# A change to a kernel

A Trainium2 kernel in Tile. Each change is traced through the code before it is run; then its result is given, and at the end why.

## The inputs

From the reference program:

~~~python
kernel_name = 'mk_conv_preact_d4_conv_nhwc128_8b66a7'
~~~

The reference program's inputs, by name, type and shape:

~~~text
x: float32 [4, 128, 128, 128]
L0_conv_w_off: float32 [72, 128]
L0_conv_b_off: float32 [72]
L0_conv_w_def: float32 [128, 128, 3, 3]
L1_conv_W: float32 [9, 128, 128]
L2_conv_Wself: float32 [128, 128]
L2_conv_Wm: float32 [128, 128]
L2_conv_Wk: float32 [128, 128]
L3_conv_norm_g: float32 [128]
L3_conv_norm_b: float32 [128]
L3_conv_left_w: float32 [128, 128]
L3_conv_left_b: float32 [128]
L3_conv_right_w: float32 [128, 128]
L3_conv_right_b: float32 [128]
L3_conv_lgate_w: float32 [128, 128]
L3_conv_lgate_b: float32 [128]
L3_conv_rgate_w: float32 [128, 128]
L3_conv_rgate_b: float32 [128]
L3_conv_ogate_w: float32 [128, 128]
L3_conv_ogate_b: float32 [128]
L3_conv_onorm_g: float32 [128]
L3_conv_onorm_b: float32 [128]
L3_conv_to_out_w: float32 [128, 128]
L3_conv_to_out_b: float32 [128]
~~~

## The kernel

This version passes the check below. Parts that the changes do not touch are left out, as marked.

~~~python
from contextlib import ExitStack
from functools import partial
from itertools import chain
import concourse.bass as bass
import concourse.tile as tile
from concourse import mybir
from concourse.masks import make_identity
from concourse._compat import with_exitstack
F32 = mybir.dt.float32
I32 = mybir.dt.int32
BF16 = mybir.dt.bfloat16
AF = mybir.ActivationFunctionType
ALU = mybir.AluOpType
AX = mybir.AxisListType
PSUM = bass.MemoryType.PSUM
DRAM = bass.MemoryType.DRAM
P = 128
B = 4
S = 128
NG = 4
NK = 9
NL = NK * NG
CG = P // NG
GS = 4
NGN = P // GS
PADW = S + 2
GN_EPS = 1e-5
LN_EPS = 1e-5
TAPS = 9
NQ = 4
DQ = P // NQ
RY, RX = 3, 4
# ... lines 33 to 44 stand in the diff
    c = Consts()
    c.ident = pool.tile([P, P], F32, name="ident")
    make_identity(nc, c.ident)
    c.ones = pool.tile([P, P], F32, name="ones")
    nc.vector.memset(c.ones, 1.0)
    c.mean = pool.tile([P, P], F32, name="mean")
    nc.vector.memset(c.mean, 1.0 / P)
# ... lines 52 to 56 left out
    nc.gpsimd.affine_select(
        out=gview, in_=gview, pattern=[[-GS, NGN], [0, GS]], compare_op=ALU.is_ge,
        fill=0.0, base=0, channel_multiplier=1,
    )
    nc.gpsimd.affine_select(
        out=gview, in_=gview, pattern=[[GS, NGN], [0, GS]], compare_op=ALU.is_ge,
        fill=0.0, base=GS - 1, channel_multiplier=-1,
# ... lines 64 to 67 left out
def scale_shift(nc, c, pool, mean, var, tag):
    std = pool.tile([P, 1], F32, name=f"std_{tag}")
    nc.scalar.activation(std, var, AF.Sqrt, bias=c.eps)
# ... lines 71 to 73 left out
    nc.vector.tensor_scalar(t, mean, s, -1.0, ALU.mult, ALU.mult)
    return std, s, t
def gn_free(nc, c, work, keep, psum, stats, tag):
# ... lines 77 to 85 left out
    nc.vector.tensor_tensor(d, mcol, mean_bc, ALU.subtract)
    nc.vector.tensor_tensor(d, d, d, ALU.mult)
    nc.vector.tensor_tensor(d, d, mv[:, :, 1], ALU.add)
    wide = work.tile([P, 2, NGN, GS], F32, name="gf_wide")
    nc.vector.tensor_copy(wide[:, 0], mcol.unsqueeze(2).to_broadcast([P, NGN, GS]))
    nc.vector.tensor_copy(wide[:, 1], d.unsqueeze(2).to_broadcast([P, NGN, GS]))
# ... lines 92 to 100 left out
def gn_part(nc, c, work, keep, psum, stats, tag):
# ... lines 102 to 108 left out
    nc.vector.tensor_tensor(d, mv[:, 0:1], mean, ALU.subtract)
    nc.vector.tensor_tensor(d, d, d, ALU.mult)
# ... lines 111 to 116 left out
def gn_steps(nc, c, work, keep, psum, stats, tag, got):
# ... lines 118 to 130 left out
    nc.vector.tensor_tensor(d, mcol, mean_bc, ALU.subtract)
    nc.vector.tensor_tensor(d, d, d, ALU.mult)
    nc.vector.tensor_tensor(d, d, mv[:, :, 1], ALU.add)
    wide = work.tile([P, 2, NGN, GS], F32, name="gf_wide")
    nc.vector.tensor_copy(wide[:, 0], mcol.unsqueeze(2).to_broadcast([P, NGN, GS]))
    nc.vector.tensor_copy(wide[:, 1], d.unsqueeze(2).to_broadcast([P, NGN, GS]))
# ... lines 137 to 142 left out
        )
    yield
    mvp = work.tile([P, 2], F32, name="gf_mvp")
    nc.vector.tensor_copy(mvp, col)
    yield
    got.extend(scale_shift(nc, c, keep, mvp[:, 0:1], mvp[:, 1:2], tag))
    yield
# ... lines 150 to 156 stand in the diff
        ps_g = ctx.enter_context(tc.tile_pool(name="l0ps_g", bufs=1, space=PSUM))
        ps_t = ctx.enter_context(tc.tile_pool(name="l0ps_t", bufs=2, space=PSUM))
        ps_v = ctx.enter_context(tc.tile_pool(name="l0ps_v", bufs=2, space=PSUM))
        ps_c = ctx.enter_context(tc.tile_pool(name="l0ps_c", bufs=1, space=PSUM))
        woff = wp.tile([P, 2 * NL], F32, name="woff")
# ... lines 162 to 176 stand in the diff
            nc.vector.memset(mask, 1.0)
            nc.gpsimd.affine_select(
                out=mask, in_=mask, pattern=[[1, LANES]], compare_op=ALU.is_ge,
                fill=0.0, base=0, channel_multiplier=-NS,
            )
            nc.gpsimd.affine_select(
# ... lines 183 to 240 stand in the diff
                nc.scalar.dma_start(
                    t[0:NXB, 0:2].rearrange("x r s c -> x (r s c)"), zrow
                )
# ... lines 244 to 263 stand in the diff
        three = ctx.enter_context(tc.tile_pool(name="l0three", bufs=3))
# ... lines 265 to 271 stand in the diff
            for r in range(S // RC):
                for h in range(2):
                    xc = one.tile([P, RC, S // 2], F32, name="xhalf")
                    nc.sync.dma_start(
                        xc, x[b, :, r * RC : (r + 1) * RC, h * S // 2 : (h + 1) * S // 2]
                    )
                    for _ in range(4):
# ... lines 279 to 285 left out
        def count_at_once(b, stats):
            for r in range(S // RC):
                xc = three.tile([P, RC, S], F32, name="xc", tag="v")
                nc.sync.dma_start(xc, x[b, :, r * RC : (r + 1) * RC, :])
                for g in range(NGN):
                    nc.vector.bn_stats(stats[:, g, r, :], xc[:, :, g * GS : (g + 1) * GS])
        def scales_of(b, stats):
            got = []
            yield from gn_steps(nc, c, one, keep, ps_g, stats, "x", got)
            _, s, t = got
            across = ps_g.tile([2 * NL, 2, P], F32, name="st_ps", tag="gn_ps")
            for i, v in enumerate((s, t)):
                diag = one.tile([P, P], F32, name=f"diag_{i}")
                nc.vector.tensor_scalar(diag, c.ident, v, None, ALU.mult)
                nc.tensor.matmul(
                    across[:, i], lhsT=c.ones[:, 0 : 2 * NL], rhs=diag, start=True, stop=True
                )
            yield
            st = keep.tile([2 * NL, 2, P], F32, name="st")
            nc.vector.tensor_copy(st, across)
            koff = keep.tile([2 * NL, S], F32, name="koff")
            nc.vector.tensor_scalar(koff, st[:, 1], wsum, boff, ALU.mult, ALU.add)
# ... lines 308 to 348 stand in the diff
                yield
                off = one.tile([2 * NL, RO, S], F32, name="off")
                nc.vector.tensor_tensor(
                    off, po, st[:, 0].unsqueeze(1).to_broadcast([2 * NL, RO, S]), ALU.mult
                )
                nc.gpsimd.tensor_tensor(
# ... lines 355 to 369 stand in the diff
                            ranges[:, i, n : n + 1], flat, AX.X, (ALU.max, ALU.min)[i]
                        )
# ... lines 372 to 408 stand in the diff
            for g in range(NG):
                nc.sync.dma_start(
                    t[g * NS : (g + 1) * NS, :, g * CG : (g + 1) * CG],
                    tabs[b][0:NXB, RY * SX * j : RY * SX * j + NS, g * CG : (g + 1) * CG].rearrange(
                        "x l c -> l x c"
# ... lines 414 to 446 stand in the diff
                    start=True, stop=True,
                )
            return vp
# ... lines 450 to 464 stand in the diff
        def finish(b, y0, y1, pc, xr, stats):
            y = y0
            while y < y1:
                r = y % RC
                if r == 0:
                    chunk[b] = two.tile([P, RC, S], F32, name="x1c")
                n = min(RC - r, y1 - y)
                nc.vector.scalar_tensor_tensor(
                    chunk[b][:, r : r + n, :], pc[:, y - y0 : y - y0 + n, :], 0.0,
# ... lines 474 to 476 left out
                if y % RC == 0:
                    to_count.extend(
                        (stats[:, g, y // RC - 1, :], chunk[b][:, :, g * GS : (g + 1) * GS])
                        for g in range(NGN)
                    )
                    nc.sync.dma_start(x1[b, :, y - RC : y, :], chunk[b])
        def count(n):
            for _ in range(min(n, len(to_count))):
                nc.vector.bn_stats(*to_count.pop(0))
        def convolved(b, y0, y1, terms, stats, first, each):
            n = y1 - y0
            xr = one.tile([P, RY, S], F32, name="xres")
            nc.sync.dma_start(xr[:, 0:n], x[b, :, y0:y1, :])
            pc = ps_c.tile([P, RY, S], F32, name="conv_ps")
            todo = [(term, kx) for term in terms for kx in range(3)]
            for m, ((ky, at, v, k0, r0, r1), kx) in enumerate(todo):
# ... lines 493 to 499 stand in the diff
            yield
            finish(b, y0, y1, pc, xr, stats)
        def terms_of(j, before, now):
            if j == 0:
                return 0, 1, [(2, 0, now, 6, 2, 3), (1, 0, now, 3, 1, 2), (0, 0, now, 0, 0, 1)]
            return RY * j - 2, RY * j + 1, [
                (0, 0, before, 0, 1, 3), (1, 0, before, 3, 2, 3),
                (0, 2, now, 0, 0, 1), (2, 0, now, 6, 0, 3), (1, 1, now, 3, 0, 2),
            ]
        blocks = [(b, j) for b in range(B) for j in range(NYB)]
        norms = [None] * B
        ready = [0] * B
        beside = {"now": None, "norms": [], "rows": 0, "count": iter(())}
# ... lines 513 to 516 left out
        def counting(b):
            stats = one.tile([P, NGN, S // RC, 6], F32, name="stats0")
            yield from count_of(b, stats)
            beside["norms"].append(scales_of(b, stats))
        def step():
            if beside["now"] is None:
                b, y0 = divmod(beside["rows"], S)
                if beside["norms"]:
# ... lines 525 to 531 stand in the diff
                next(beside["now"])
            except StopIteration:
                beside["now"] = None
# ... lines 535 to 569 stand in the diff
        for n in range(3):
            load_group(n)
        count_at_once(0, stats)
        for _ in scales_of(0, stats):
            pass
        load_row(0)
# ... lines 576 to 584 stand in the diff
            if n + 1 < len(blocks):
                pixel_tiles[n + 1] = load_pixels(*blocks[n + 1])
            pix = pixel_tiles.pop(n)
            m = ms.pop(n).rearrange("p k r c -> p (k r) c")
# ... lines 589 to 614 stand in the diff
                    next(beside["count"], None)
                elif b + 1 < B:
                    beside["count"] = counting(b + 1)
            for _ in convs:
                pass
            if j == 0:
                if b:
                    count(len(to_count))
                    beside["norms"].append(x1_norm(b - 1, stats))
                stats = one.tile([P, NGN, S // RC, 6], F32, name="stats1")
            if not end:
                convs = convolved(b, *terms_of(j, before, v), stats, 6 if j else 9, 2)
            else:
                keep_samples(*vps)
                vps = None
                ve = one.tile([P, 3, 1, PADW], F32, name="ve")
                vek = ve.rearrange("p k r c -> p (k r) c")
                for i in range(NG_X):
                    keep_samples(sample(me, pix, i, 3), vek, i, 3)
# ... lines 634 to 641 left out
        for _ in convs:
            pass
        count(len(to_count))
        beside["norms"].append(x1_norm(B - 1, stats))
        while step():
            pass
        ends = wp.tile([2 * NL, 2], F32, name="ends")
        nc.vector.tensor_reduce(ends[:, 0:1], ranges[:, 0], AX.X, ALU.max)
        nc.vector.tensor_reduce(ends[:, 1:2], ranges[:, 1], AX.X, ALU.min)
        most = wp.tile([2 * NL, 1], F32, name="most")
        nc.vector.scalar_tensor_tensor(most, ends[:, 1:2], -1.0, ends[:, 0:1], ALU.mult, ALU.max)
# ... lines 653 to 656 left out
        row = wp.tile([1, 1], F32, name="most_row")
        nc.vector.tensor_reduce(row, most_ps, AX.X, ALU.max)
        nc.vector.tensor_scalar(row, row, 1.0, None, ALU.is_gt)
        far = small.tile([1, 1], I32, name="far")
        nc.vector.tensor_copy(far, row)
        return norms, far
def deform_general(tc, c, norms, x, w_off, b_off, w_def, x1, imgs):
    nc = tc.nc
    RC = 16
    RB = 4
    YB = 8
    with ExitStack() as ctx:
        wp = ctx.enter_context(tc.tile_pool(name="l0w", bufs=1))
        keep = ctx.enter_context(tc.tile_pool(name="l0keep", bufs=2))
        one = ctx.enter_context(tc.tile_pool(name="l0one", bufs=1))
        two = ctx.enter_context(tc.tile_pool(name="l0two", bufs=2))
        three = ctx.enter_context(tc.tile_pool(name="l0three", bufs=3))
        ps_g = ctx.enter_context(tc.tile_pool(name="l0ps_g", bufs=1, space=PSUM))
        ps_i = ctx.enter_context(tc.tile_pool(name="l0ps_i", bufs=1, space=PSUM))
        ps_o = ctx.enter_context(tc.tile_pool(name="l0ps_o", bufs=1, space=PSUM))
        ps_t = ctx.enter_context(tc.tile_pool(name="l0ps_t", bufs=3, space=PSUM))
        ps_c = ctx.enter_context(tc.tile_pool(name="l0ps_c", bufs=2, space=PSUM))
        woff = wp.tile([P, 2 * NL], F32, name="woff")
        nc.scalar.dma_start(woff, w_off)
        wdef = wp.tile([P, NK, P], F32, name="wdef")
        nc.scalar.dma_start(wdef, w_def)
        base = wp.tile([P, 2, 3, 3, NG], F32, name="base")
        basei = wp.tile([P, 2, 3, 3, NG], I32, name="basei")
        nc.gpsimd.iota(
            basei[:, 0], pattern=[[1, 3], [0, 3], [0, NG]], base=0, channel_multiplier=0
        )
        nc.gpsimd.iota(
            basei[:, 1], pattern=[[0, 3], [1, 3], [0, NG]], base=0, channel_multiplier=1
        )
        nc.vector.tensor_copy(base, basei)
        base = base.rearrange("p d i j g -> p (d i j g)")
        boff = wp.tile([P, 2 * NL], F32, name="boff")
        nc.scalar.dma_start(boff, b_off.partition_broadcast(P))
        nc.vector.tensor_tensor(base, base, boff, ALU.add)
        rowi = wp.tile([P, S], I32, name="rowi")
        nc.gpsimd.iota(rowi, pattern=[[1, S]], base=0, channel_multiplier=0)
        row = wp.tile([P, S], F32, name="row")
        nc.vector.tensor_copy(row, rowi)
        groupi = wp.tile([P, NK, NG], I32, name="groupi")
        nc.gpsimd.iota(
            groupi, pattern=[[0, NK], [PADW, NG]], base=0, channel_multiplier=0
        )
        group = wp.tile([P, NK, NG], F32, name="group")
# ... lines 705 to 708 left out
        wsum = wp.tile([P, 2 * NL], F32, name="wsum")
        nc.vector.tensor_copy(wsum, wsum_ps)
        rim = wp.tile([104, 5, 3 * 2 * CG], F32, name="rim")
        nc.vector.memset(rim, 0.0)
        for img in imgs:
            edge = img.rearrange("(p r x) e -> p r (x e)", p=104, r=5)
            nc.scalar.dma_start(edge[:, :, 0 : 2 * CG], rim[:, :, 0 : 2 * CG])
            nc.scalar.dma_start(edge[:, :, (PADW * 2 - 3) * 2 * CG :], rim)
        def norm_and_table(b):
            stats = one.tile([P, NGN, S // RC, 6], F32, name="stats0")
            for r in range(S // RC):
                xc = two.tile([P, RC, S], F32, name="xstat")
                nc.sync.dma_start(xc, x[b, :, r * RC : (r + 1) * RC, :])
# ... lines 722 to 724 left out
            _, s, t = gn_free(nc, c, one, keep, ps_g, stats, "x")
            koff = keep.tile([P, 2 * NL], F32, name="koff")
            nc.vector.scalar_tensor_tensor(koff, wsum, t, base, ALU.mult, ALU.add)
            got[b] = (s, koff)
            yield
            table = imgs[b].rearrange("(y x) (k e) -> x y k e", x=PADW, k=2)
            def block():
                return three.tile([P, YB, NG, 2, CG], F32, name="pair")
            def put(tile_, y, n):
                src = tile_[:, 0:n].rearrange("p y g k e -> p (y g) (k e)")
                rows = slice(y * NG, (y + n) * NG)
                nc.sync.dma_start(table[1 : S + 1, rows, 0, :], src)
                nc.scalar.dma_start(table[0:S, rows, 1, :], src)
            now = block()
            nc.vector.memset(now[:, 0, :, 0, :], 0.0)
            for y0 in range(0, S, YB):
                xr = two.tile([P, YB, S], F32, name="xrows")
                nc.sync.dma_start(xr, x[b, :, y0 : y0 + YB, :])
                after = block()
                if y0 + YB == S:
                    nc.vector.memset(after[:, 0, :, 1, :], 0.0)
                    nc.vector.memset(after[:, 1], 0.0)
                for h in range(0, YB, 4):
                    pt = ps_i.tile([P, 4, NG, CG], F32, name="img_ps")
                    for i in range(4):
                        nc.tensor.transpose(
                            pt[:, i].rearrange("p g e -> p (g e)"), xr[:, h + i, :], c.ident
                        )
                    nc.scalar.activation(
                        now[:, h : h + 4, :, 1, :], pt, AF.Identity, bias=t, scale=s
                    )
                    n = min(4, YB - h - 1)
                    nc.scalar.activation(
                        now[:, h + 1 : h + 1 + n, :, 0, :], pt[:, 0:n], AF.Identity, bias=t, scale=s
                    )
                    if n < 4:
                        nc.scalar.activation(
                            after[:, 0, :, 0, :], pt[:, 3], AF.Identity, bias=t, scale=s
                        )
                put(now, y0, YB)
                now = after
# ... lines 766 to 768 left out
        def samples(b, y0, s, koff, xr):
# ... lines 770 to 774 left out
            nc.vector.scalar_tensor_tensor(
                pf, po, s, koff.unsqueeze(1).to_broadcast([P, RB, 2 * NL]), ALU.mult, ALU.add
            )
            nc.vector.tensor_tensor(
                p[:, :, 0, :], p[:, :, 0, :],
                row[:, y0 : y0 + RB].unsqueeze(2).to_broadcast([P, RB, NL]), ALU.add,
            )
            nc.vector.tensor_scalar(pf, pf, 0.0, float(S + 1), ALU.max, ALU.min)
            fi = two.tile([P, RB, 2, NL], I32, name="floori")
# ... lines 784 to 787 left out
            nc.vector.tensor_tensor(over, f, p, ALU.is_gt)
            nc.vector.tensor_tensor(f, f, over, ALU.subtract)
            fr = two.tile([P, 2, RB, 2, NL], F32, name="frac")
            nc.vector.tensor_tensor(fr[:, 1], p, f, ALU.subtract)
            nc.vector.tensor_scalar(fr[:, 0], fr[:, 1], -1.0, 1.0, ALU.mult, ALU.add)
            at = two.tile([P, RB, NL], F32, name="at")
            nc.vector.scalar_tensor_tensor(
                at, f[:, :, 0, :], float(NG * PADW), f[:, :, 1, :], ALU.mult, ALU.add
            )
            idx = two.tile([P, RB, NL], I32, name="idx")
            nc.vector.tensor_tensor(
                idx, at, group.unsqueeze(1).to_broadcast([P, RB, NL]), ALU.add
# ... lines 800 to 808 left out
        for _ in norm_and_table(0):
            pass
        for b in range(B):
# ... lines 812 to 814 left out
            for y0 in range(0, S, RB):
# ... lines 816 to 820 left out
                pc = ps_c.tile([P, RB, S], F32, name="conv_ps")
                for i in range(RB):
# ... lines 823 to 842 left out
                    for k in range(0, NK, 3):
                        pt = ps_t.tile([P, 3, S], F32, name="val_ps")
# ... lines 845 to 852 left out
                r0 = y0 % RC
# ... lines 854 to 869 left out
def scan_layer(tc, c, small, x1, w, norms, x2T):
    nc = tc.nc
    RB = 4
    PAD = TAPS // 2
    WP = S + 2 * PAD
    HB = B // 2
# ... lines 876 to 879 left out
    with ExitStack() as ctx:
        wp = ctx.enter_context(tc.tile_pool(name="l1w", bufs=1))
        two = ctx.enter_context(tc.tile_pool(name="l1two", bufs=2))
        three = ctx.enter_context(tc.tile_pool(name="l1three", bufs=3))
        ps_x = ctx.enter_context(tc.tile_pool(name="l1ps_x", bufs=4, space=PSUM))
        ps_c = ctx.enter_context(tc.tile_pool(name="l1ps_c", bufs=4, space=PSUM))
        wt = wp.tile([P, TAPS, P], F32, name="wconv")
        nc.scalar.dma_start(wt, w.rearrange("k i o -> i k o"))
        carry = [
            [wp.tile([P, HB, WP], F32, name=f"carry_{i}_{h}") for h in range(2)] for i in range(2)
# ... lines 890 to 893 left out
        def rows(y0):
# ... lines 895 to 910 left out
        ready = {0: turned(chunks[0], 0)}
        for y in range(S):
# ... lines 913 to 920 left out
            if y:
                for h in range(2):
                    pc = ps_c.tile([P, HB, S], F32, name="conv1_ps")
                    for k in range(TAPS):
                        nc.tensor.matmul(
                            pc, lhsT=wt[:, k, :], rhs=old[h][:, :, k : k + S],
# ... lines 927 to 941 left out
            if i == RB - 1:
# ... lines 943 to 949 left out
                part = two.tile([P, B, S], F32, name="part")
# ... lines 951 to 954 left out
def message_and_triangle(tc, c, x2T, counted, w2, w3, out):
# ... lines 956 to 961 left out
    with ExitStack() as ctx:
        wp = ctx.enter_context(tc.tile_pool(name="l3w", bufs=1))
# ... lines 964 to 987 left out
        with tc.tile_pool(name="l3prep", bufs=1) as prep, tc.tile_pool(
            name="l3ps_w", bufs=2, space=PSUM
        ) as ps_w:
# ... lines 991 to 1006 left out
            nc.vector.tensor_scalar(bwide, c.ones, bcol, None, ALU.mult)
            gained = prep.tile([P, NP_], F32, name="gained")
            nc.vector.tensor_scalar(gained, raw, gcol, None, ALU.mult)
# ... lines 1010 to 1024 left out
        one = ctx.enter_context(tc.tile_pool(name="l3one", bufs=1))
        two = ctx.enter_context(tc.tile_pool(name="l3two", bufs=2))
        ps_s = ctx.enter_context(tc.tile_pool(name="l3ps_s", bufs=2, space=PSUM))
        ps_a = ctx.enter_context(tc.tile_pool(name="l3ps_a", bufs=4, space=PSUM))
        ps_b = ctx.enter_context(tc.tile_pool(name="l3ps_b", bufs=2, space=PSUM))
        for b in range(B):
# ... lines 1031 to 1033 left out
            _, _, s2, t2 = gn_part(nc, c, two, two, ps_s, stats2[:, b], "x2")
            ws = one.tile([P, P], F32, name="ws")
            nc.vector.tensor_scalar(ws, wself, s2, None, ALU.mult)
            tsum = two.tile([P, 1], F32, name="tsum")
            nc.vector.tensor_scalar(tsum, t2, float(S), None, ALU.mult)
            msg = one.tile([P, 2, S], F32, name="msg")
            nc.vector.tensor_scalar(msg[:, 0], sum_w[:, b], s2, tsum, ALU.mult, ALU.add)
            nc.vector.tensor_scalar(msg[:, 1], sum_h[:, b], s2, tsum, ALU.mult, ALU.add)
            twide = one.tile([P, S], F32, name="twide")
            nc.vector.tensor_scalar(twide, c.ones, t2, None, ALU.mult)
# ... lines 1044 to 1063 left out
            for y0 in range(0, S, 16):
                nc.scalar.activation(
                    X[:, y0 : y0 + 16, :], X[:, y0 : y0 + 16, :], AF.Identity, bias=t3, scale=s3
                )
            back = one.tile([P, P], F32, name="back")
            nc.vector.tensor_scalar(back, c.ident, std3, None, ALU.mult)
            mwide = one.tile([P, P], F32, name="mwide")
            nc.vector.tensor_scalar(mwide, c.ones, m3, None, ALU.mult)
# ... lines 1072 to 1089 left out
            nc.scalar.activation(rstd, pv, AF.Sqrt, bias=c.eps)
            nc.vector.reciprocal(rstd, rstd)
            prod = []
            for q in range(NQ):
# ... lines 1094 to 1096 left out
                for j0 in range(0, S, 4):
# ... lines 1098 to 1103 left out
                    for j in range(4):
                        nc.vector.scalar_tensor_tensor(
                            pre[:, j], pp[:, j], rstd[:, j0 + j : j0 + j + 1], pbias[:, cols],
                            ALU.mult, ALU.add,
# ... lines 1108 to 1110 left out
                    nc.vector.tensor_tensor(
                        left[:, j0 : j0 + 4, :], pre[:, :, 0:DQ], sig[:, :, 0:DQ], ALU.mult
                    )
                    nc.gpsimd.tensor_tensor(
                        right[:, j0 : j0 + 4, :], pre[:, :, DQ : 2 * DQ], sig[:, :, DQ:], ALU.mult
                    )
                for d0 in range(0, DQ, 4):
                    pt = ps_b.tile([P, 4, S], F32, name="tri_ps", tag="ps_b")
                    for d in range(4):
                        nc.tensor.matmul(
                            pt[:, d], lhsT=right[:, :, d0 + d], rhs=left[:, :, d0 + d],
                            start=True, stop=True,
                        )
                    nc.scalar.copy(left[:, :, d0 : d0 + 4], pt.rearrange("p d j -> p j d"))
                prod.append(left)
            gcols = slice(NQ * 4 * DQ, NP_)
            for j0 in range(0, S, JB):
# ... lines 1128 to 1134 left out
                nc.vector.tensor_scalar(mu, mu, 1.0 / P, None, ALU.mult)
                cen = two.tile([P, JB, P], F32, name="cen")
                for q in range(NQ):
                    nc.vector.tensor_tensor(
                        cen[:, :, q * DQ : (q + 1) * DQ], prod[q][:, j0 : j0 + JB, :],
                        mu.unsqueeze(2).to_broadcast([P, JB, DQ]), ALU.subtract,
# ... lines 1141 to 1145 left out
                nc.scalar.activation(rs, rs, AF.Sqrt, bias=c.eps, scale=1.0 / P)
                nc.vector.reciprocal(rs, rs)
                gate = one.tile([P, JB, P], F32, name="gate")
                for h in range(0, JB, 4):
# ... lines 1150 to 1155 left out
                    for j in range(4):
                        jj = j0 + h + j
                        nc.vector.scalar_tensor_tensor(
                            gate[:, h + j], pg[:, j], rstd[:, jj : jj + 1], pbias[:, gcols],
                            ALU.mult, ALU.add,
                        )
                nc.scalar.activation(gate, gate, AF.Sigmoid)
                for j in range(JB):
                    nc.vector.scalar_tensor_tensor(
                        cen[:, j], cen[:, j], rs[:, j : j + 1], og, ALU.mult, ALU.mult
                    )
                nc.gpsimd.tensor_tensor(
                    cen, cen, ob.unsqueeze(1).to_broadcast([P, JB, P]), ALU.add
                )
                nc.vector.tensor_tensor(cen, cen, gate, ALU.mult)
                res = two.tile([P, JB, P], F32, name="res")
                for h in range(0, JB, 4):
                    pt = ps_b.tile([P, 4, P], F32, name="gT_ps", tag="ps_b")
                    for j in range(4):
                        nc.tensor.transpose(pt[:, j], cen[:, h + j], c.ident)
                    gT = two.tile([P, 4, P], F32, name="gT")
                    nc.scalar.copy(gT, pt)
# ... lines 1178 to 1183 left out
                    nc.vector.tensor_tensor(
                        res[:, h : h + 4], po, lastb.unsqueeze(1).to_broadcast([P, 4, P]), ALU.add
# ... lines 1186 to 1188 left out
def tile_preact_convs(ctx: ExitStack, tc: tile.TileContext, x, w_off, b_off, w_def, w_conv,
                      wself_T, wm_T, wk_T, *rest):
    nc = tc.nc
    *w3, out = rest
    cpool = ctx.enter_context(tc.tile_pool(name="consts", bufs=1))
    small = ctx.enter_context(tc.tile_pool(name="small", bufs=1))
    dram = ctx.enter_context(tc.tile_pool(name="dram", bufs=1, space=DRAM))
    c = make_consts(nc, cpool)
# ... lines 1197 to 1205 stand in the diff
    norms, far = deform_layer(tc, c, small, x, w_off, b_off, w_def, x1, tabs, offs)
    with tc.If(nc.values_load(far, min_val=0, max_val=1) > 0):
        deform_general(tc, c, norms, x, w_off, b_off, w_def, x1, imgs)
    counted = scan_layer(tc, c, small, x1, w_conv, norms, x2T)
    message_and_triangle(tc, c, x2T, counted, (wself_T, wm_T, wk_T), w3, out)
_L3 = ["norm_g", "norm_b", "left_w", "left_b", "right_w", "right_b", "lgate_w", "lgate_b",
       "rgate_w", "rgate_b", "ogate_w", "ogate_b", "onorm_g", "onorm_b", "to_out_w", "to_out_b"]
def kernel(**inputs):
# ... lines 1214 to 1219 left out
    laid = {
        "x": a["x"],
        "w_off": a["L0_conv_w_off"].reshape(NG, NK, 2, P).transpose(3, 2, 1, 0).reshape(P, 2 * NL),
        "b_off": a["L0_conv_b_off"].reshape(NG, NK, 2).transpose(2, 1, 0).reshape(1, 2 * NL),
        "w_def": a["L0_conv_w_def"].reshape(P, P, NK).transpose(1, 2, 0),
# ... lines 1225 to 1239 left out
    args.append(
        nc.dram_tensor("out_0_dram", (B, S, S, P), F32, kind="ExternalOutput").ap()
# ... lines 1242 to 1246 left out
~~~

## The check

Each version is built for the chip and then run in the instruction-level simulator with its race detector on. The run must end, and the outputs must be finite and agree with the reference within bounds. A version can fail by a data race, a semaphore race, a deadlock, NaN or inf, wrong values, a read of memory that it has not written, or a refusal by the build. The simulator fills memory that was never written with NaN and refuses most reads of bytes that still belong to an earlier tile. Tile gives a tile its slot at its first write; tiles of one tag take their slots in the order in which the code first writes them, while other ready work may be reordered; a deadlock over slots is found when the kernel is built.

## Change 1, to the kernel above

~~~diff
--- before.py
+++ after.py
@@ -33,12 +33,14 @@
 SY, SX = RY + 2, RX + 2
 NS = SY * SX
 LANES = NS * NG
-NXB = S // RX
-NG_X = NXB // 4
+NXB = S // RX + 1
+NG_X = S // RX // 4
 NYB = S // RY + 1
 NSPLIT = 3
-NPAR = (NK + 1) // 2
-OW = PADW + 2
+NPART = 2 * NSPLIT
+OW = S + 4
+OH = S + 6
+NROW = OH * OW
 class Consts:
     pass
 def make_consts(nc, pool):
@@ -150,7 +152,9 @@
 def deform_layer(tc, c, small, x, w_off, b_off, w_def, x1, tabs, offs):
     nc = tc.nc
     RC = 16
+    RP = 8
     RO = 4
+    NROWS = 1 + NG * NPART
     NB = RY * PADW
     with ExitStack() as ctx:
         wp = ctx.enter_context(tc.tile_pool(name="l0w", bufs=1))
@@ -162,15 +166,14 @@
         nc.scalar.dma_start(woff, w_off)
         boff = wp.tile([2 * NL, 1], F32, name="boff")
         nc.scalar.dma_start(boff, b_off.rearrange("o n -> n o"))
-        wneg = wp.tile([P, NK, P], F32, name="wneg")
-        nc.scalar.dma_start(wneg, w_def)
-        nc.vector.tensor_scalar(wneg, wneg, -1.0, None, ALU.mult)
+        wdef = wp.tile([P, NK, P], F32, name="wdef")
+        nc.scalar.dma_start(wdef, w_def)
         wsum_ps = ps_g.tile([2 * NL, 1], F32, name="wsum_ps", tag="gn_ps")
         nc.tensor.matmul(wsum_ps, lhsT=woff, rhs=c.ones[:, 0:1], start=True, stop=True)
         wsum = wp.tile([2 * NL, 1], F32, name="wsum")
         nc.vector.tensor_copy(wsum, wsum_ps)
         ranges = wp.tile([2 * NL, 2, B * S // RO], F32, name="ranges")
-        spread = wp.tile([P, LANES], BF16, name="spread")
+        spread = wp.tile([P, RX, P], BF16, name="spread")
         nc.vector.memset(spread, 0.0)
         with tc.tile_pool(name="l0prep", bufs=1) as prep:
             mask = prep.tile([NG, LANES], F32, name="mask")
@@ -183,58 +186,47 @@
                 out=mask, in_=mask, pattern=[[-1, LANES]], compare_op=ALU.is_ge,
                 fill=0.0, base=NS - 1, channel_multiplier=NS,
             )
-            mask16 = prep.tile([NG, LANES], BF16, name="mask16")
-            nc.vector.tensor_copy(mask16, mask)
-            ones16 = prep.tile([1, LANES], BF16, name="ones16")
-            nc.vector.memset(ones16, 1.0)
-            placei = prep.tile([1, 2, LANES], I32, name="placei")
-            nc.gpsimd.iota(
-                placei[:, 0], pattern=[[0, NG * SY], [-1, SX]], base=0, channel_multiplier=0
-            )
-            nc.gpsimd.iota(
-                placei[:, 1], pattern=[[0, NG], [-1, SY], [0, SX]], base=0, channel_multiplier=0
-            )
-            place16 = prep.tile([1, 2, LANES], BF16, name="place16")
-            nc.vector.tensor_copy(place16, placei)
+            mask = mask.rearrange("p (g y x) -> p g y x", y=SY, x=SX)
+            picks = prep.tile([NG, 2, 3, RX, LANES], BF16, name="picks")
+            nc.vector.memset(picks, 0.0)
+            for d in range(2):
+                for place in range(RX):
+                    for after, factors in ((-1, (-1, 1, 0)), (0, (1, -2, 1)), (1, (0, 1, 0))):
+                        at = place + 1 + after
+                        if at >= (SX, SY)[d]:
+                            continue
+                        for i, f in enumerate(factors):
+                            to = picks[:, d, i, place].rearrange(
+                                "p (g y x) -> p g y x", y=SY, x=SX
+                            )
+                            to, of = (
+                                (v[:, :, :, at] if d == 0 else v[:, :, at]) for v in (to, mask)
+                            )
+                            if i == 2 and f:
+                                nc.vector.memset(to, 1.0)
+                            elif f:
+                                nc.vector.tensor_scalar(to, of, float(f), None, ALU.mult)
             for q in range(4):
                 p0 = 32 * q
-                nc.sync.dma_start(spread[p0 : p0 + 1, :], ones16)
-                nc.sync.dma_start(spread[p0 + 1 : p0 + 2, :], place16[:, q // 2, :])
-                for n in range(NSPLIT):
-                    p1 = p0 + 2 + n * NG
-                    nc.sync.dma_start(spread[p1 : p1 + NG, :], mask16)
-            bx = prep.tile([P, OW], I32, name="bx")
-            nc.gpsimd.iota(
-                bx[:, 0:S], pattern=[[0, NXB], [1, RX]], base=1, channel_multiplier=0
-            )
-            nc.gpsimd.iota(bx[:, S:OW], pattern=[[1, OW - S]], base=RX + 1, channel_multiplier=0)
-            by = prep.tile([P, RY + 1], I32, name="by")
-            nc.gpsimd.iota(by, pattern=[[1, RY + 1]], base=1, channel_multiplier=0)
-            def moving(name, taps, rows, first):
+                nc.scalar.dma_start(
+                    spread[p0 : p0 + 1, :, 0:LANES], picks[0:1, q // 2, 2]
+                )
+                for n in range(NPART):
+                    p1 = p0 + 1 + n
+                    nc.scalar.dma_start(
+                        spread[p1 : p0 + NROWS : NPART, :, 0:LANES], picks[:, q // 2, n // NSPLIT]
+                    )
+            def moving(name, taps, rows):
                 t = wp.tile([P, taps, rows, OW], BF16, name=name)
                 nc.vector.memset(t, 0.0)
                 for q in range(4):
-                    p0 = 32 * q
-                    nc.vector.memset(t[p0 : p0 + 2], 1.0)
-                    if q < 2:
-                        nc.vector.tensor_copy(
-                            t[p0 : p0 + 1].rearrange("p k r c -> p (k r) c"),
-                            bx[p0 : p0 + 1].unsqueeze(1).to_broadcast([1, taps * rows, OW]),
-                        )
-                    else:
-                        for k in range(taps):
-                            nc.vector.tensor_copy(
-                                t[p0 : p0 + 1, k],
-                                by[p0 : p0 + 1, first : first + rows].unsqueeze(2).to_broadcast(
-                                    [1, rows, OW]
-                                ),
-                            )
+                    nc.vector.memset(t[32 * q : 32 * q + 1], 1.0)
                 return t
-            places = [moving(f"places_{i}", NPAR, RY, 0) for i in range(3)]
-            last = moving("places_last", 2, 1, RY)
+            parts_of = [moving(f"parts_of_{i}", 6, RY) for i in range(3)]
+            last = moving("parts_of_last", 2, 1)
             zrow = prep.tile([NXB, 2 * SX * P], F32, name="zrow")
             nc.vector.memset(zrow, 0.0)
-            zoff = prep.tile([NSPLIT * NG, 2 * OW], BF16, name="zoff")
+            zoff = prep.tile([NL * NSPLIT, 2, 4 * OW], BF16, name="zoff")
             nc.vector.memset(zoff, 0.0)
             for b in range(B):
                 t = tabs[b].rearrange("x (r s) c -> x r s c", s=SX)
@@ -244,20 +236,19 @@
                 nc.scalar.dma_start(
                     t[0:NXB, S + 2 : S + 3].rearrange("x r s c -> x (r s c)"), zrow[:, 0 : SX * P]
                 )
-                for r0 in range(0, S, NXB):
-                    nc.scalar.dma_start(
-                        t[0:1, 2 + r0 : 2 + r0 + NXB, 0:2].rearrange("x r s c -> (x r) (s c)"),
-                        zrow[:, 0 : 2 * P],
-                    )
-                for k in range(NK):
-                    ky = k // 3
-                    for d in range(2):
-                        o = offs[b][d, k % 2, :, k // 2]
-                        if ky < 2:
-                            n = 2 - ky
-                            nc.scalar.dma_start(o[:, (PADW - n) * OW :], zoff[:, 0 : n * OW])
-                        if ky > 0:
-                            nc.scalar.dma_start(o[:, 0 : ky * OW], zoff[:, 0 : ky * OW])
+                for r0 in range(0, S, NXB - 1):
+                    for xb, s0, n in ((0, 0, 2), (NXB - 1, 2, RX)):
+                        nc.scalar.dma_start(
+                            t[xb : xb + 1, 2 + r0 : 1 + r0 + NXB, s0 : s0 + n].rearrange(
+                                "x r s c -> (x r) (s c)"
+                            ),
+                            zrow[0 : NXB - 1, 0 : n * P],
+                        )
+                o = offs[b].rearrange("(p h) c -> p h c", p=NL * NSPLIT)
+                for h in range(2):
+                    o2 = o[:, 2 * h : 2 * h + 2]
+                    nc.scalar.dma_start(o2[:, :, 0 : 2 * OW], zoff[:, :, 0 : 2 * OW])
+                    nc.scalar.dma_start(o2[:, :, (S + 2) * OW :], zoff)
         keep = ctx.enter_context(tc.tile_pool(name="l0keep", bufs=2))
         one = ctx.enter_context(tc.tile_pool(name="l0one", bufs=1))
         two = ctx.enter_context(tc.tile_pool(name="l0two", bufs=2))
@@ -265,7 +256,7 @@
         pixels = [wp.tile([P, NXB, P], F32, name=f"pixels_{i}") for i in range(2)]
         for t in pixels:
             nc.vector.memset(t, 0.0)
-        parts = wp.tile([2 * NL, NSPLIT, RC * OW + 4], BF16, name="parts")
+        parts = wp.tile([2 * NL, NPART, RP, OW], BF16, name="parts")
         nc.vector.memset(parts, 0.0)
         scales = {}
         def count_of(b, stats):
@@ -308,41 +299,35 @@
             scales[b] = (s, t, st, koff)
             yield
         loaded = {}
-        to_store = []
         def load_group(n):
             if n not in loaded and n < B * S // RO:
                 b, y = n * RO // S, n * RO % S
                 loaded[n] = three.tile([P, RO, S], F32, name="xin")
                 nc.sync.dma_start(loaded[n], x[b, :, y : y + RO, :])
-        def store(n):
-            for _ in range(min(n, len(to_store))):
-                to_store.pop(0)()
         def prepared(b, y0):
             s, t, st, koff = scales[b]
             table = tabs[b].rearrange("x (r s) c -> x r s c", s=SX)
-            for h in range(0, RC, RO):
+            for h in range(0, RP, RO):
                 n = (b * S + y0 + h) // RO
                 load_group(n)
                 load_group(n + 1)
                 load_group(n + 2)
                 xc = loaded.pop(n)
-                if h % (2 * RO) == 0:
+                if h == 0:
                     rows = one.tile([P, 2 * RO, P], F32, name="rows")
                 pt = ps_g.tile([P, RO, P], F32, name="img_ps", tag="gn_ps")
                 for i in range(RO):
                     nc.tensor.transpose(pt[:, i], xc[:, i, :], c.ident)
                 yield
-                h0 = h % (2 * RO)
-                nc.scalar.activation(rows[:, h0 : h0 + RO], pt, AF.Identity, bias=t, scale=s)
-                if h0:
-                    r0 = 2 + y0 + h - RO
+                nc.scalar.activation(rows[:, h : h + RO], pt, AF.Identity, bias=t, scale=s)
+                if h + RO == RP:
                     for q in range(RX):
                         src = rows[q:S:RX]
-                        nc.sync.dma_start(table[0:NXB, r0 : r0 + 2 * RO, q + 2, :], src)
-                        if q >= 2:
-                            nc.sync.dma_start(
-                                table[1 : NXB + 1, r0 : r0 + 2 * RO, q - 2, :], src
-                            )
+                        for x0, at in ((0, q + 2), (1, q - 2)):
+                            if at >= 0:
+                                nc.sync.dma_start(
+                                    table[x0 : x0 + NXB - 1, 2 + y0 : 2 + y0 + RP, at, :], src
+                                )
                 yield
                 po = ps_g.tile([2 * NL, RO, S], F32, name="off_ps", tag="gn_ps")
                 nc.tensor.matmul(po, lhsT=woff, rhs=xc, start=True, stop=True)
@@ -355,15 +340,11 @@
                     off, off, koff.unsqueeze(1).to_broadcast([2 * NL, RO, S]), ALU.add
                 )
                 yield
-                if h == 0:
-                    store(len(to_store))
                 flat = off.rearrange("p r c -> p (r c)")
                 rest = one.tile([2 * NL, RO, S], F32, name="rest")
                 left = off
                 for i in range(NSPLIT):
-                    part = parts[:, i, h * OW : (h + RO) * OW].rearrange(
-                        "p (r c) -> p r c", c=OW
-                    )[:, :, 2 : S + 2]
+                    part = parts[:, i, h : h + RO, 2 : S + 2]
                     nc.scalar.copy(part, left)
                     if i < 2:
                         nc.vector.tensor_reduce(
@@ -372,37 +353,40 @@
                     if i + 1 < NSPLIT:
                         nc.gpsimd.tensor_tensor(rest, left, part, ALU.subtract)
                         left = rest
+                    nc.vector.scalar_tensor_tensor(
+                        parts[:, NSPLIT + i, h : h + RO, 2 : S + 2], off, 0.0, part,
+                        ALU.is_gt, ALU.mult,
+                    )
                     yield
-            def store_tap(k, d):
-                ky, kx = k // 3 - 1, k % 3 - 1
-                r0 = (y0 + ky + 1) * OW
-                p0 = d * NL + k * NG
-                nc.sync.dma_start(
-                    offs[b][d, k % 2, :, k // 2, r0 : r0 + RC * OW].rearrange(
-                        "(n g) c -> g n c", g=NG
-                    ),
-                    parts[p0 : p0 + NG, :, 1 - kx : 1 - kx + RC * OW],
-                )
-                if (k, d) == (NK - 1, 1):
-                    ready[b] = y0 + RC
-            to_store.extend(partial(store_tap, k, d) for k in range(NK) for d in range(2))
-        def load_places(b, j):
-            t = places[(b * NYB + j) % 3]
-            for q in range(4):
-                n = NPAR - q % 2
-                nc.sync.dma_start(
-                    t[32 * q + 2 : 32 * q + 2 + NSPLIT * NG, 0:n].rearrange("p k r c -> p k (r c)"),
-                    offs[b][1 - q // 2, q % 2, :, 0:n, j * RY * OW : (j + 1) * RY * OW],
-                )
-            if j + 1 == NYB:
-                for q in range(4):
-                    n = 2 - q % 2
+            at = (y0 + 2) * OW
+            nc.sync.dma_start(
+                offs[b].rearrange("(l n) c -> l n c", n=NPART)[:, :, at : at + RP * OW],
+                parts.rearrange("l n r c -> l n (r c)"),
+            )
+            ready[b] = y0 + RP
+        def load_parts(t, b, j, rows, taps):
+            for d in range(2):
+                for kx in range(3):
+                    p0 = 64 * (1 - d) + 32 * (kx // 2) + 1
+                    k0 = kx % 2 * len(taps)
+                    first = ((d * 3 + taps[0]) * 3 + kx) * NG * NPART
                     nc.sync.dma_start(
-                        last[32 * q + 2 : 32 * q + 2 + NSPLIT * NG, 0:n].rearrange(
+                        t[p0 : p0 + NROWS - 1, k0 : k0 + len(taps)].rearrange(
                             "p k r c -> p k (r c)"
                         ),
-                        offs[b][1 - q // 2, q % 2, :, 3 : 3 + n, (PADW - 1) * OW :],
-                    )
+                        bass.AP(
+                            offs[b].tensor,
+                            offs[b].offset
+                            + first * NROW + (RY * j + 2 - taps[0]) * OW + 2 - kx,
+                            [[NROW, NROWS - 1], [3 * NG * NPART * NROW - OW, len(taps)],
+                             [1, rows * OW]],
+                        ),
+                    )
+        def load_offsets(b, j):
+            t = parts_of[(b * NYB + j) % 3]
+            load_parts(t, b, j, RY, (0, 1, 2))
+            if j + 1 == NYB:
+                load_parts(last, b, NYB, 1, (2,))
             return t
         def load_pixels(b, j):
             t = pixels[(b * NYB + j) % 2]
@@ -414,33 +398,36 @@
                     ),
                 )
             return t
-        def spread_offsets(par, src, k, rows):
+        def spread_offsets(src, kx, slot, rows, first):
             tp = ps_t.tile([P, 2, 512], F32, name="t_ps")
             n = rows * PADW
-            for d in range(2):
-                p0 = 64 * d + 32 * par
+            for i in range(RX):
+                p0 = 32 * (kx // 2)
                 nc.tensor.matmul(
-                    tp[0:LANES, d, 0:n].rearrange("p (r c) -> p r c", c=PADW),
-                    lhsT=spread[p0 : p0 + 14, :],
-                    rhs=src[p0 : p0 + 14, k, :, 0:PADW], start=True, stop=True,
-                )
+                    tp[:, 0, 0:n].rearrange("p (r c) -> p r c", c=PADW)[:, :, i:PADW:RX],
+                    lhsT=spread[p0 : p0 + NROWS, i, :],
+                    rhs=src[p0 : p0 + NROWS, slot, :, i:PADW:RX], start=True, stop=True,
+                )
+                if i < rows:
+                    p0 += 64
+                    nc.tensor.matmul(
+                        tp[:, 1, i * PADW : (i + 1) * PADW],
+                        lhsT=spread[p0 : p0 + NROWS, first + i, :],
+                        rhs=src[p0 : p0 + NROWS, slot, i, 0:PADW], start=True, stop=True,
+                    )
             return tp, n
         def tents(tp, n):
-            d = three.tile([LANES, 2, NB], F32, name="dist")
-            nc.scalar.activation(d[:, :, 0:n], tp[0:LANES, :, 0:n], AF.Abs)
-            nc.scalar.activation(d[:, 0, 0:n], d[:, 0, 0:n], AF.Relu, bias=1.0, scale=-1.0)
-            return d, n
-        def product(m, d, n, engine):
-            nc.vector.tensor_scalar(
-                d[:, 1, 0:n], d[:, 1, 0:n], 1.0, 1.0, ALU.min, ALU.subtract
-            )
-            engine.tensor_tensor(m, d[:, 1, 0:n], d[:, 0, 0:n], ALU.mult)
+            tent = three.tile([LANES, NB], F32, name="tent")
+            nc.scalar.copy(tent[:, 0:n], tp[0:LANES, 0, 0:n])
+            return tp, tent, n
+        def product(m, tp, tent, n):
+            nc.vector.tensor_tensor(m, tp[0:LANES, 1, 0:n], tent[:, 0:n], ALU.mult)
         def sample(m, pix, i, rows):
             n = rows * RX
             vp = ps_v.tile([P, 4 * n + 2 * rows], F32, name="v_ps")
-            for h in range(4):
+            for h in range(4 if i + 1 < NG_X else 5):
                 xb = 4 * i + h
-                w = RX + 2 if xb + 1 == NXB else RX
+                w = RX if h < 4 else 2
                 nc.tensor.matmul(
                     vp[:, h * n : h * n + rows * w].rearrange("p (k c) -> p k c", c=w),
                     lhsT=pix[0:LANES, xb, :], rhs=m[:, :, RX * xb : RX * xb + w],
@@ -450,15 +437,15 @@
         def keep_samples(vp, v, i, rows):
             n = rows * RX
             c0 = 4 * RX * i
-            full = 4 if i + 1 < NG_X else 3
-            nc.vector.tensor_copy(
-                v[:, :, c0 : c0 + full * RX].rearrange("p k (h c) -> p k h c", c=RX),
-                vp[:, 0 : full * n].rearrange("p (h k c) -> p k h c", h=full, c=RX),
-            )
-            if full < 4:
+            to = v[:, :, c0 : c0 + 4 * RX].rearrange("p k (h c) -> p k h c", c=RX)
+            of = vp[:, 0 : 4 * n].rearrange("p (h k c) -> p k h c", h=4, c=RX)
+            if i % 2:
+                nc.scalar.copy(to, of)
+            else:
+                nc.vector.tensor_copy(to, of)
+            if i + 1 == NG_X:
                 nc.vector.tensor_copy(
-                    v[:, :, c0 + full * RX :],
-                    vp[:, full * n :].rearrange("p (k c) -> p k c", c=RX + 2),
+                    v[:, :, c0 + 4 * RX :], vp[:, 4 * n :].rearrange("p (k c) -> p k c", c=2)
                 )
         chunk = {}
         to_count = []
@@ -493,7 +480,7 @@
                 if m >= first and (m - first) % each == 0:
                     yield
                 nc.tensor.matmul(
-                    pc[:, at : at + r1 - r0, :], lhsT=wneg[:, 3 * ky + kx, :],
+                    pc[:, at : at + r1 - r0, :], lhsT=wdef[:, 3 * ky + kx, :],
                     rhs=v[:, k0 + kx, r0:r1, kx : kx + S],
                     start=m == 0, stop=m + 1 == len(todo),
                 )
@@ -525,7 +512,7 @@
                     beside["now"] = beside["norms"].pop(0)
                 elif b < B and b in scales:
                     beside["now"] = prepared(b, y0)
-                    beside["rows"] += RC
+                    beside["rows"] += RP
                 else:
                     return False
             try:
@@ -535,35 +522,29 @@
             return True
         def need(b, row):
             while ready[b] <= min(row, S - 1):
-                store(len(to_store))
-                if ready[b] <= min(row, S - 1) and not step():
+                if not step():
                     next(beside["count"], None)
-        DONE = [1, 2, 3, 5, 6, 7, 8, 9]
-        assert len(DONE) == NG_X
+        assert NK == NG_X + 1
         rows_in, spreads, tentss, ms = {}, {}, {}, {}
         made = [0, 0, 0]
         def advance(stage, upto):
             while made[stage] < min(upto, NK * len(blocks)):
                 n, k = divmod(made[stage], NK)
+                ky, kx = divmod(k, 3)
                 if stage == 0:
-                    spreads[n, k] = spread_offsets(k % 2, rows_in[n], k // 2, RY)
+                    spreads[n, k] = spread_offsets(rows_in[n], kx, kx % 2 * 3 + ky, RY, 0)
                 elif stage == 1:
                     tentss[n, k] = tents(*spreads.pop((n, k)))
                 else:
                     if k == 0:
                         ms[n] = two.tile([LANES, NK, RY, PADW], F32, name="m")
-                    product(
-                        ms[n][:, k].rearrange("p r c -> p (r c)"), *tentss.pop((n, k)),
-                        nc.gpsimd if k % 2 else nc.vector,
-                    )
+                    product(ms[n][:, k].rearrange("p r c -> p (r c)"), *tentss.pop((n, k)))
                 made[stage] += 1
-        def target(unit):
-            return NK * (unit // NG_X + 1) + DONE[unit % NG_X]
         def load_row(n):
             if n < len(blocks):
                 b, j = blocks[n]
                 need(b, RY * j + 2)
-                rows_in[n] = load_places(b, j)
+                rows_in[n] = load_offsets(b, j)
         order = {getattr(mybir.EngineType, e) for e in ("PE", "Activation", "DVE", "Pool", "SP")}
         ctx.enter_context(tc.manual_schedule(engines=order))
         stats = one.tile([P, NGN, S // RC, 6], F32, name="stats0")
@@ -576,9 +557,9 @@
         load_row(1)
         pixel_tiles = {0: load_pixels(*blocks[0])}
         for k in range(NK + 2):
+            advance(2, k - 1)
             advance(0, k + 1)
             advance(1, k)
-            advance(2, k - 1)
         vps, before, convs, stats = None, None, iter(()), None
         for n, (b, j) in enumerate(blocks):
             load_row(n + 2)
@@ -589,26 +570,23 @@
             end = j + 1 == NYB
             if end:
                 me = one.tile([LANES, 3, PADW], F32, name="me")
-                ends = [None] * 3
             v = three.tile([P, NK, RY, PADW], F32, name="v")
             vk = v.rearrange("p k r c -> p (k r) c")
             for i in range(NG_X):
-                unit = n * NG_X + i
                 if vps is not None:
                     keep_samples(*vps)
-                advance(0, target(unit + 2))
                 next(convs, None)
+                advance(2, made[2] + 1)
+                if end and i < 3:
+                    product(me[:, i, :], *tents(*spread_offsets(last, i, i % 2, 1, RY)))
                 vps = sample(m, pix, i, NK * RY), vk, i, NK * RY
-                advance(1, target(unit + 1))
-                advance(2, target(unit))
-                if end and i < 6:
-                    kx = i // 2
-                    if i % 2 == 0:
-                        ends[kx] = spread_offsets(kx % 2, last, kx // 2, 1)
-                    else:
-                        product(me[:, kx, :], *tents(*ends[kx]), nc.vector)
+                advance(1, made[2] + 1)
+                advance(0, made[2] + 2)
+                if i == NG_X // 2:
+                    advance(2, made[2] + 1)
+                    advance(1, made[2] + 1)
+                    advance(0, made[2] + 2)
                 count(6)
-                store(3)
                 for _ in range(2 if ready[b] < min(S, RY * j + 26) else 1):
                     step()
                 if not (j == 0 and i == 0):
@@ -1197,9 +1175,9 @@
     imgs = [
         dram.tile([PADW * NG * PADW, 4 * CG], F32, name=f"img_{b}") for b in range(B)
     ]
-    tabs = [dram.tile([NXB + 1, (S + 3) * SX, P], F32, name=f"tab_{b}") for b in range(B)]
+    tabs = [dram.tile([NXB, (S + 3) * SX, P], F32, name=f"tab_{b}") for b in range(B)]
     offs = [
-        dram.tile([2, 2, NSPLIT * NG, NPAR, PADW * OW], BF16, name=f"off_{b}") for b in range(B)
+        dram.tile([2 * NL * NPART, NROW], BF16, name=f"off_{b}") for b in range(B)
     ]
     x1 = dram.tile([B, S, S, S], F32, name="x1")
     x2T = dram.tile([B, P, S, S], F32, name="x2T")
~~~

### Trace

1. Inventory, in diff order.
 - Constants: `NXB` 33, `NG_X` still 8, `NPART` 6, `OW` 132 (unchanged), `OH` 134, `NROW` 17688, `NROWS` 25, `RP` 8.
 - Weights are no longer negated. `spread` becomes [128,4,128].
 - New `picks`; `moving`, `zoff` and the zero fills of `tabs` and `offs` change.
 - `parts` becomes [72,6,8,132], and `to_store`/`store` go.
 - `prepared` works on 8 rows and adds a `scalar_tensor_tensor`.
 - `load_parts` reads `offs` through a hand-built `bass.AP`.
 - `spread_offsets`, `tents`, `product`, `sample`, `keep_samples` are rewritten. `t_ps` now lives until `product`.
 - The `advance` order in the block loop changes; DRAM shapes change.

2. Mathematics of `picks`. For an offset o with |o|≤1 the weights are max(-o,0), 1-|o|, max(o,0). The factors give -o+relu(o), o-2relu(o)+1 and relu(o), which match. Lane `at = place + 1 + after` holds base pixel plus `after`. The largest `at` is 5 for x (`SX` 6); for y, place 3, after 1 gives 5, skipped by `at >= (SX, SY)[d]`. That skip drops row 129, which is outside the image. Product and `wdef` are both positive now, so the signs agree.

3. `spread` rows. `spread[p1 : p0 + NROWS : NPART]` with n=0 names p0+1,7,13,19; n=5 names p0+6,12,18,24. That is four partitions each, so row 1+6g+n holds group g, part n. Rows 25 to 31 are not read. The DMAs are bf16 to bf16 with shape [4,4,120] on both sides.

4. Does `offs` order match? The store views row l*6+n with l = 36d+4k+g. `first` is (9d+3ky+kx)*24, and 24 consecutive rows run over (g,n), landing at p0+6g+n after the constant row: equal to step 3. x (d=1) goes to quadrants 0 and 1, y to 2 and 3, and `picks[:, q // 2, ...]` has x first. Slots `kx % 2 * 3 + ky` equal `k0` plus the tap index.

5. Rows and columns. In `terms_of` a row r of block j serves output y = 3j+r-ky, stored at y+2, and the AP starts at row 3j+2-ky. The tap step `3 * NG * NPART * NROW - OW` moves one row up per ky. Column c serves x = c-kx, at c-kx+2, hence `2 - kx`. For c up to 129 the index reaches at most 131, so no used column wraps. `last` uses j=43, ky=2: row 129, y=127, correct.

6. The run of 396 elements from column 2-kx goes 2-kx elements into the next row. Could that row be unwritten? Block j reads the first bytes of y=3j+3, while `need` only asks for 3j+2. At j=7 that is y=24, a chunk edge, so `ready` of exactly 24 would read unwritten DRAM. Initial loads: j=0,1 touch y=3,6 under ready 8; j=2 forces 16; j=3,4 touch 12,15. Block 7 is loaded in block 5. Each chunk takes about 15 steps, and a block makes up to 16 while `ready[b] < min(S, RY*j+26)`, so from 16 about three chunks pass beforehand; two suffice. Later, even one step per iteration gives over four rows per block against three used. At the image end the next row is 131 at most, inside the fill of rows 130 to 133. The margin holds by count, not by a guard.

7. Zero fills. `o2[:, :, (S + 2) * OW :]` is 4*132 = 528 wide and `zoff` is [108,2,528]; the head fill is 264 wide. Data rows 2 to 129 come from `at = (y0 + 2) * OW`, with zero side columns from the memset of `parts`. In `tabs`, block 0 lanes 0,1 and block 32 lanes 2 to 5 are zeroed for 32 rows at a time. The stores cover lanes q+2 in blocks 0 to 31 and q-2 in 1 to 32. Every byte of `pixels` loaded has a writer.

8. PSUM in `spread_offsets`. Residues 0..3 of 130 columns cover bank 0 (33,33,32,32 columns per row); `i < rows` covers bank 1. Each `start=True` clears bits, not data, and nothing accumulates across the four. Do two row tiles write one bank? Bank 0 takes quadrant 0 or 1, bank 1 quadrant 2 or 3, one per tile, so no. The Trainium skill's PSUM page says such writes into one bank would be an error.

9. Slots of `t_ps` (two) with the longer life. Prologue: k=2 runs product 0 before spread 2; it ends at made=(11,10,9). In the loop, product p comes first, leaving one tile live. The `me` tile is the second and is released by its own product. Then tent p+1 and spread p+2 make two. The repeat at i=4 keeps that order, giving nine per block. Every release stands earlier in the code than the reuse, so in-order engines cannot lock.

10. Other rotations. `ms[n+1]` is first written in block n, after all samples of n-1. `parts_of` index n+2 replaces n-1, whose spreads are done. Spreads reach block n+2 at the end of block n, after `load_row(n + 2)`.

11. `sample` on the last i has h=4, w=2, xb=32: width 4*108+54 = 486, one bank. At i=7 `nc.scalar.copy` and `nc.vector.tensor_copy` both read that bank. Two readers would collide on the chip, but Tile serialises two engines on one bank of a tensor.

12. Legality: `product` has one PSUM input; GpSimd no longer computes there. `(off > 0) * part` reads an unmodified `off`, since the subtraction writes `rest`. No operand pair starts in different quadrants.

13. Space: `wp` gains 784 + 1024 + 2376 bytes, and dist-to-tent saves 4680. `prep` grows under 5 KiB and is closed before the big pools. PSUM stays at 1+4+2+1 = 8 banks.

14. Removed `store` calls: the store now stands directly before `ready[b] = y0 + RP`, so code order is write, then load. Ordering through the hand-built AP rests on it carrying `offs[b].tensor`; the printed lines show no separate handle.

15. Weighing: no fault was found. The riskiest access is the over-run in step 6 together with the raw AP of step 14; the closing lines are the lookahead `RY * j + 26` and `offs[b].tensor`. The forecast is that the version passes.

Verdict before the run: it passes the check (chance of passing: 75 in 100).

### Result

The version passed the check. It also gave the right result on a Trainium2 chip.

## Why change 1 passed

A near version deadlocked:

~~~text
DeadlockException: Deadlock detected!
Tile t_ps_954 (needed by I-955, InstMatmult from kernel.py::406) is waiting for a slot of tag 't_ps' (without tag= or offset=, a tile's tag is its name) of pool 'l0ps_t' (bufs=2); all of that tag's slots are held by t_ps_920, t_ps_946.
Tile xin_1018 (needed by I-1019, InstDMACopy from kernel.py::306) is waiting for a slot of tag 'xin' (without tag= or offset=, a tile's tag is its name) of pool 'l0three' (bufs=3); all of that tag's slots are held by xin_844, xin_869, xin_928.
If the tiles on a line above must be live at the same time, raise bufs= for their tag or give some of them another tag.
  line 1221, in kernel: with _tile.TileContext(nc) as tc:
~~~

From that version to this one:

~~~diff
--- before.py
+++ after.py
@@ -525,6 +525,5 @@
                 if not step():
                     next(beside["count"], None)
-        DONE = [1, 2, 3, 5, 6, 7, 8, 9]
-        assert len(DONE) == NG_X
+        assert NK == NG_X + 1
         rows_in, spreads, tentss, ms = {}, {}, {}, {}
         made = [0, 0, 0]
@@ -542,6 +541,4 @@
                     product(ms[n][:, k].rearrange("p r c -> p (r c)"), *tentss.pop((n, k)))
                 made[stage] += 1
-        def target(unit):
-            return NK * (unit // NG_X + 1) + DONE[unit % NG_X]
         def load_row(n):
             if n < len(blocks):
@@ -577,14 +574,17 @@
             vk = v.rearrange("p k r c -> p (k r) c")
             for i in range(NG_X):
-                unit = n * NG_X + i
                 if vps is not None:
                     keep_samples(*vps)
                 next(convs, None)
-                advance(2, target(unit))
+                advance(2, made[2] + 1)
                 if end and i < 3:
                     product(me[:, i, :], *tents(*spread_offsets(last, i, i % 2, 1, RY)))
                 vps = sample(m, pix, i, NK * RY), vk, i, NK * RY
-                advance(1, target(unit + 1))
-                advance(0, target(unit + 2))
+                advance(1, made[2] + 1)
+                advance(0, made[2] + 2)
+                if i == NG_X // 2:
+                    advance(2, made[2] + 1)
+                    advance(1, made[2] + 1)
+                    advance(0, made[2] + 2)
                 count(6)
                 for _ in range(2 if ready[b] < min(S, RY * j + 26) else 1):
~~~

The riskiest place is tag `t_ps`, with `bufs=2`. Before, `tents` copied both halves to `dist` with `AF.Abs`, so a tile was free as soon as `tents` had read it. Now `product` reads `tp[0:LANES, 1, 0:n]`, and the tile lives from spread to product.

The lines that keep it right are `advance(2, made[2] + 1)`, then `advance(1, made[2] + 1)` and `advance(0, made[2] + 2)`. One product frees a slot before one new spread. The prologue ends at made = (11, 10, 9), two tiles live, and no later point exceeds two. The fifth iteration's extra trio keeps that order.

The near version asked for `target(unit + 2)` spreads, and `DONE` jumps from 3 to 5. In block 0 at i = 1, products reach 11 and spreads 14, so three tiles must be live. The message shows it: `t_ps_954` waits while `t_ps_920` and `t_ps_946` hold both slots. The freeing product stands later in code, likely behind vector work from `step()` that needs PE results queued after the blocked matmul. The `xin` line is likely a consequence: PE readers of those tiles are stuck too.

The rule comes from the message and code: a tag's live tiles may not exceed `bufs` where the release is ordered after the new write.

The trace in hindsight. The forecast was right. Step 9 decided it: the counts (11, 10, 9), one live tile after the product, the `me` tile as second, and nine per block all recount correctly. Step 13's byte figures, step 11's 486 columns and step 8's bank split also hold.

Step 6's margin was by count, not a guard, and step 14 rested on how the builder treats the hand-built access pattern. The simulator run ended with its race detector on and neither doubt turned into a failure. The chip run gave the right result too.

To carry over. When a change makes a later stage read a rotating PSUM tile directly, recount the tiles live at each step of the software pipeline against `bufs`, including any step that advances by two, and check that each release precedes the write that needs its slot.
